# A change to a kernel

A Trainium2 kernel in Tile. Each change is traced through the code before it is run; then its result is given, and at the end why.

## The inputs

The reference program's inputs, by name, type and shape:

~~~text
x: float32 [64, 128, 256]
ctx_1024: float32 [64, 128, 256]
L0_attn_W_in: float32 [256, 1024]
L0_attn_conv_w: float32 [512, 1, 4]
L0_attn_conv_b: float32 [512]
L0_attn_W_x: float32 [512, 33]
L0_attn_A_log: float32 [512, 16]
L0_attn_D_skip: float32 [512]
L0_attn_W_out: float32 [512, 256]
L0_attn_gamma: float32 [256]
L0_attn_beta: float32 [256]
L0_xattn_Wq: float32 [256, 256]
L0_xattn_Wk: float32 [256, 256]
L0_xattn_Wv: float32 [256, 256]
L0_ffn_shared_gate: float32 [512, 256]
L0_ffn_shared_up: float32 [512, 256]
L0_ffn_shared_down: float32 [256, 512]
L0_ffn_gate_w: float32 [8, 256, 512]
L0_ffn_up_w: float32 [8, 256, 512]
L0_ffn_down_w: float32 [8, 512, 256]
L0_ffn_router_w: float32 [8, 256]
L0_ffn_routing_bias: float32 [8]
~~~

## The kernel

This version passes the check below. Parts that the changes do not touch are left out, as marked.

~~~python
from contextlib import ExitStack
from types import SimpleNamespace
import numpy as np
import concourse.bass as bass
import concourse.tile as tile
from concourse import mybir
from concourse._compat import with_exitstack
from concourse.masks import make_identity
F32 = mybir.dt.float32
AF = mybir.ActivationFunctionType
ALU = mybir.AluOpType
AX = mybir.AxisListType
P = 128
L = 128
D = 256
KD = D // P
DI = 512
CI = DI // P
NS = 16
TAPS = 4
NX = 2 * NS + 1
FF = 512
CF = FF // P
NE = 8
NF = NE + 1
GB = 4
T = GB * L
EPS = 1e-5
Q = 16
NQ = L // Q
NB = NQ - 1
TS = 128
# ... lines 33 to 38 stand in the diff
def _any_decay(ctx, K):
    tc, nc = K.tc, K.tc.nc
    NG = K.x.shape[0] // GB
    x, ctxT, ffn, out = K.x, K.ctxT, K.ffn, K.out
# ... lines 43 to 45 left out
    a_neg, dsk, w_out_s, wq_s, wk_s, wv_s = K.a_neg, K.dsk, K.w_out_s, K.wq_s, K.wk_s, K.wv_s
    rot_s, dec, rw, rb, bef = K.rot_s, K.dec, K.rw, K.rb, K.bef
    wstream = ctx.enter_context(tc.tile_pool(name="g_wstream", bufs=2))
    one = ctx.enter_context(tc.tile_pool(name="g_one", bufs=1))
    two = ctx.enter_context(tc.tile_pool(name="g_two", bufs=2))
    ring = ctx.enter_context(tc.tile_pool(name="g_ring", bufs=3))
    small = ctx.enter_context(tc.tile_pool(name="g_small", bufs=4))
    dram = ctx.enter_context(tc.tile_pool(name="g_dram", bufs=2, space=bass.MemoryType.DRAM))
    pm = ctx.enter_context(tc.tile_pool(name="g_pm", bufs=2, space=bass.MemoryType.PSUM))
    pg = ctx.enter_context(tc.tile_pool(name="g_pg", bufs=2, space=bass.MemoryType.PSUM))
    pu = ctx.enter_context(tc.tile_pool(name="g_pu", bufs=2, space=bass.MemoryType.PSUM))
    pd = ctx.enter_context(tc.tile_pool(name="g_pd", bufs=2, space=bass.MemoryType.PSUM))
    const = ctx.enter_context(tc.tile_pool(name="g_decays", bufs=1))
    NDA = 4
    da = []
    for i in range(NDA):
        t = const.tile([P, 2, GB, L], F32, name=f"da{i}")
        nc.gpsimd.memset(t[:, :, :, 0:1], 0.0)
        da.append(t)
    def layernorm(dst, src):
        mv = small.tile([P, GB, 2], F32, name="mv")
        for b in range(GB):
            st = small.tile([P, nc.vector.BN_STATS_DIM], F32, name="st")
            nc.vector.bn_stats(st, src[:, b, :])
            nc.vector.bn_aggr(mv[:, b, :], st)
# ... lines 71 to 75 left out
        for b in range(GB):
            nc.vector.tensor_scalar(
                dst[:, b, :], src[:, b, :], mv[:, b, 0:1], rstd[:, b : b + 1],
                ALU.subtract, ALU.mult,
            )
    def transposed(dst, src, scale=None, bias=None):
        for k in range(KD):
# ... lines 83 to 91 left out
    def seqs(ap):
        return ap.rearrange("p (b l) -> p b l", l=L)
# ... lines 94 to 103 left out
    def load_x(g):
        xt = ring.tile([P, GB, D], F32, name="xt", bufs=3)
        nc.gpsimd.dma_start(out=xt, in_=x[g * GB : (g + 1) * GB].rearrange("b l d -> l b d"))
        return xt
    def front(st):
        xt = st["xt"]
        xn = one.tile([P, GB, D], F32, name="xn")
        yield from layernorm(xn, xt)
        yield
        xnT = two.tile([P, KD, T], F32, name="xnT")
# ... lines 114 to 116 left out
        xcf = xc.rearrange("p c b l -> p c (b l)")
# ... lines 118 to 139 left out
        bcs = one.tile([2 * NS, T], F32, name="bcs")
# ... lines 141 to 146 left out
        rows = dram.tile([NX, T], F32, name="rows")
# ... lines 148 to 155 left out
        up = small.tile([P, GB], F32, name="up", bufs=1)
# ... lines 157 to 161 left out
        flat = small.tile([P, GB], F32, name="flat", bufs=1)
# ... lines 163 to 180 left out
        acc = two.tile([P, CI, T], F32, name="acc")
        for c in range(CI):
            nc.scalar.activation(acc[:, c, :], xcf[:, c, :], AF.Copy, scale=dsk[:, c : c + 1])
        st.update(xnT=xnT, xcf=xcf, rows=rows, dlb=dlb, acc=acc)
    def scan(st):
        dlb3, acc = seqs(st["dlb"]), st["acc"]
        pairs = st["rows"][0 : 2 * NS, :].rearrange("(t n) l -> n t l", t=2)
        def ahead(n):
# ... lines 189 to 199 left out
        nc.vector.tensor_tensor(u, st["xcf"], st["dlb"].unsqueeze(1).to_broadcast([P, CI, T]), ALU.mult)
# ... lines 201 to 216 left out
    def after(g, st):
        xt, acc = st["xt"], st["acc"]
# ... lines 219 to 222 left out
        for c in range(CI):
            ps = pm.tile([P, T], F32, name="pm")
            project(ps, w_in_s, DI + c * P, st["xnT"])
            sz = two.tile([P, T], F32, name="sz")
# ... lines 227 to 246 left out
        def rotated(w, src, table, name):
            ev = pm.tile([P, T], F32, name="pm")
# ... lines 249 to 252 left out
            sin = rot_s[:, table + 1, :].unsqueeze(1).to_broadcast([P, GB, L])
            r = one.tile([P, 2, T], F32, name=name)
            r0, r1 = seqs(r[:, 0, :]), seqs(r[:, 1, :])
            tmp = two.tile([P, GB, L], F32, name="tmp")
# ... lines 257 to 259 left out
            tmp2 = two.tile([P, GB, L], F32, name="tmp")
# ... lines 261 to 289 left out
        x2 = two.tile([P, GB, D], F32, name="x2")
# ... lines 291 to 301 left out
    def experts(g, x2):
        SZ = KD * FF
# ... lines 304 to 308 left out
        x2T = two.tile([P, KD, T], F32, name="x2T")
# ... lines 310 to 325 left out
        eq = small.tile([P, GB, NE, NE], F32, name="eq", bufs=1)
# ... lines 327 to 359 left out
        waiting = []
        for f in range(NF):
# ... lines 362 to 364 left out
            hid = []
            for c in range(CF):
# ... lines 367 to 370 left out
                hc = ring.tile([P, T], F32, name="hc", bufs=6)
# ... lines 372 to 375 left out
                if waiting:
                    down(*waiting.pop(0))
                    yield
                    if not waiting and f + 1 < NF:
# ... lines 380 to 382 left out
            waiting = [(f, wd, hid, j) for j in range(GB // 2)]
        for job in waiting:
# ... lines 385 to 391 left out
    owed = {"side": 0.0, "moe": 0.0}
    def attend(g):
        yield from after(g, state[g])
        moe.append(experts(g, state[g]["x2"]))
    def advance(kind, gens, rate):
        owed[kind] += rate
        while owed[kind] >= 1.0 and gens:
            owed[kind] -= 1.0
            try:
                next(gens[0])
            except StopIteration:
                gens.pop(0)
        if not gens:
            owed[kind] = 0.0
    state[0]["xt"] = load_x(0)
    for _ in front(state[0]):
        pass
    side = []
    for g in range(NG):
        if g > 0:
            side.append(attend(g - 1))
        if g + 1 < NG:
            state[g + 1]["xt"] = load_x(g + 1)
            side.append(front(state[g + 1]))
        for _ in scan(state[g]):
            advance("side", side, SIDE)
            advance("moe", moe, UNITS)
        while side:
            advance("side", side, 1.0)
    side.append(attend(NG - 1))
    while side:
        advance("side", side, 1.0)
        advance("moe", moe, UNITS)
    while moe:
        advance("moe", moe, 1.0)
def shared_decay(K):
    with ExitStack() as ctx:
        _shared_decay(ctx, K)
def _shared_decay(ctx, K):
    tc, nc = K.tc, K.tc.nc
    NG = K.x.shape[0] // GB
# ... lines 433 to 435 left out
    )
    a_row, dsk, w_out_s, wq_s, wk_s, wv_s = K.a_row, K.dsk, K.w_out_s, K.wq_s, K.wk_s, K.wv_s
    rot_s, dec, rw, rb, bef = K.rot_s, K.dec, K.rw, K.rb, K.bef
    KB = NB * NS
# ... lines 440 to 445 stand in the diff
    gu = ctx.enter_context(tc.tile_pool(name="gu", bufs=3, space=bass.MemoryType.PSUM))
    chains = ExitStack()
    one = chains.enter_context(tc.tile_pool(name="one", bufs=1))
    def selected(t, pattern, base, channel, op=ALU.is_ge, fill=0.0):
        nc.gpsimd.affine_select(
            out=t, in_=t, compare_op=op, fill=fill, base=base, pattern=pattern,
            channel_multiplier=channel,
# ... lines 453 to 459 left out
    chunk = const.tile([P, NQ, Q], F32, name="chunk")
    nc.gpsimd.memset(chunk, 1.0)
    selected(chunk, [[-Q, NQ], [0, Q]], 0, 1)
    selected(chunk, [[Q, NQ], [0, Q]], Q - 1, -1)
# ... lines 464 to 466 left out
    causal = const.tile([P, NQ, Q], F32, name="causal")
    nc.vector.tensor_tensor(causal.rearrange("p j i -> p (j i)"), upto, chunkf, ALU.mult)
    place = const.tile([P, Q], F32, name="place")
    nc.vector.tensor_reduce(place, causal.rearrange("p j i -> p i j"), AX.X, ALU.add)
    halves, halvesT = [], []
    for side in range(2):
        t = const.tile([P, NB, NS], F32, name=f"half{side}")
        nc.gpsimd.memset(t, 1.0)
        b0, half = 0, L // 2
        while half >= Q:
            nb = L // (2 * half)
            v = t[:, b0 : b0 + nb, :]
            selected(v, [[-2 * half, nb], [0, NS]], -side * half, 1)
            selected(v, [[2 * half, nb], [0, NS]], side * half + half - 1, -1)
            b0, half = b0 + nb, half // 2
        halves.append(t.rearrange("p j n -> p (j n)"))
        ps = pm.tile([KB, P], F32, name="pm")
        nc.tensor.transpose(ps, halves[side], ident)
        tT = const.tile([KB, P], F32, name=f"halfT{side}")
        nc.vector.tensor_copy(tT, ps)
        halvesT.append(tT)
    a_col = const.tile([KB, 1], F32, name="a_col")
    with nc.allow_non_contiguous_dma(reason="a vector over partitions, once"):
        for j in range(NB):
            nc.sync.dma_start(out=a_col[j * NS : (j + 1) * NS, :], in_=K.a_log[0, :].unsqueeze(1))
    nc.scalar.activation(a_col, a_col, AF.Exp)
    nc.vector.tensor_scalar(a_col, a_col, -1.0, None, ALU.mult)
    SZ = KD * FF
    shared_w = const.tile([P, 3 * SZ], F32, name="shared_w")
# ... lines 496 to 498 left out
    begin = const.tile([P, NE], F32, name="begin")
    nc.gpsimd.iota(begin, pattern=[[CAP, NE]], base=-1, channel_multiplier=0,
                   allow_small_or_imprecise_dtypes=True)
    order = const.tile([P, 2, NE], F32, name="order")
    nc.vector.memset(order[:, 0, :], 0.0)
    nc.vector.memset(order[:, 1, :], 1.0)
# ... lines 505 to 515 stand in the diff
        out=xs[NE * CAP :, :].rearrange("(i p) d -> p i d", p=P),
        in_=zeros.unsqueeze(1).to_broadcast([P, NE - 1, D]),
    )
    def layernorm(dst, src):
        mv = small.tile([P, GB, 2], F32, name="mv")
        for b in range(GB):
            st = small.tile([P, nc.vector.BN_STATS_DIM], F32, name="st")
            nc.vector.bn_stats(st, src[:, b, :])
            nc.vector.bn_aggr(mv[:, b, :], st)
# ... lines 525 to 535 left out
    def transposed(dst, src, scale=None, bias=None):
        for k in range(KD):
# ... lines 538 to 540 left out
            if scale is None:
# ... lines 542 to 546 left out
    def seqs(ap):
        return ap.rearrange("p (b l) -> p b l", l=L)
    def project(ps, w, col, src):
        for k in range(KD):
            nc.tensor.matmul(
                ps, lhsT=w[:, k, col : col + P], rhs=src[:, k, :],
                start=(k == 0), stop=(k == KD - 1),
            )
    def project_rows(ps, src, w, cols):
        chunks = len(src)
# ... lines 557 to 571 stand in the diff
        xcf = xc.rearrange("p c b l -> p c (b l)")
        for c in range(CI):
            ps = pm.tile([P, T], F32, name="pm")
            project(ps, w_in_s, c * P, xnT)
            ps3 = seqs(ps)
            nc.scalar.activation(
                xcf[:, c, :], ps, AF.Identity,
# ... lines 579 to 586 left out
        nc.scalar.activation(xcf, xcf, AF.Silu)
        sz = one.tile([P, CI, T], F32, name="sz")
        for c in range(CI):
            ps = pm.tile([P, T], F32, name="pm")
            project(ps, w_in_s, DI + c * P, xnT)
            nc.scalar.activation(sz[:, c, :], ps, AF.Silu)
            yield
        pbc = pm.tile([NX, T], F32, name="pm")
        for c in range(CI):
# ... lines 596 to 602 stand in the diff
        yield
        ptk = pm.tile([P, GB, NX], F32, name="pm")
        for b in range(GB):
            nc.tensor.transpose(ptk[:, b, :], bcs[:, b * L : (b + 1) * L], ident[0:NX, 0:NX])
        tok = small.tile([P, GB, NX], F32, name="tok", bufs=1)
        nc.vector.tensor_copy(tok, ptk)
        bj = one.tile([KB, T], F32, name="bj")
        cj = one.tile([KB, T], F32, name="cj")
        for t, r in ((bj, rows[0:NS, :]), (cj, rows[NS : 2 * NS, :])):
            nc.sync.dma_start(
                out=t, in_=r.unsqueeze(0).to_broadcast([NB, NS, T])
            )
        chunks = dram.tile([NQ, GB, NS, Q], F32, name="chunks")
        for b in range(GB):
            nc.sync.dma_start(
# ... lines 618 to 624 stand in the diff
        )
        yield
        raw = small.tile([P, GB], F32, name="raw", bufs=1)
        nc.vector.tensor_copy(raw, tok[:, :, NX - 1])
# ... lines 629 to 632 left out
        up = small.tile([P, GB], F32, name="up", bufs=1)
        nc.vector.tensor_scalar(up, e, 1.0, None, ALU.add)
        lg = small.tile([P, GB], F32, name="lg", bufs=1)
        nc.scalar.activation(lg, up, AF.Ln)
        dd = small.tile([P, GB], F32, name="dd", bufs=1)
        nc.vector.tensor_scalar(dd, up, 1.0, None, ALU.subtract)
        flat = small.tile([P, GB], F32, name="flat", bufs=1)
        nc.vector.tensor_scalar(flat, dd, 0.0, None, ALU.is_equal)
        nc.vector.tensor_tensor(dd, dd, flat, ALU.add)
# ... lines 642 to 644 left out
        nc.vector.tensor_tensor(lg, lg, flat, ALU.add)
# ... lines 646 to 649 left out
        st.update(xcf=xcf, sz=sz, dl=dl, tok=tok, bj=bj, cj=cj, cq=cq)
    def scan(st):
        xcf, dl, tok, bj, cj, cq = (st[k] for k in ("xcf", "dl", "tok", "bj", "cj", "cq"))
        for t, h in ((bj, halvesT[0]), (cj, halvesT[1])):
            nc.gpsimd.tensor_tensor(seqs(t), seqs(t), h.unsqueeze(1).to_broadcast([KB, GB, L]), ALU.mult)
        d1 = small.tile([P, GB, Q], F32, name="d1", bufs=1)
        nc.vector.tensor_tensor(
            d1, dl.unsqueeze(2).to_broadcast([P, GB, Q]), place.unsqueeze(1).to_broadcast([P, GB, Q]), ALU.mult
# ... lines 658 to 664 stand in the diff
        )
        nc.scalar.activation(eq, eq, AF.Exp)
# ... lines 667 to 680 stand in the diff
        yield
        nc.vector.tensor_tensor(eq, eq, cq, ALU.mult)
        nc.vector.tensor_tensor(
            eq, eq, tok[:, :, 0:NS].unsqueeze(3).to_broadcast([P, GB, NS, Q]), ALU.mult
# ... lines 685 to 691 stand in the diff
        mtf = mt.rearrange("p b j i -> p b (j i)")
        pmt = pm.tile([P, GB, L], F32, name="pm")
        for b in range(GB):
            nc.tensor.matmul(
# ... lines 696 to 699 left out
        xd = one.tile([P, GB, DI], F32, name="xd")
        for b in range(GB):
            ps = pm.tile([P, DI], F32, name="pm")
            for c in range(CI):
# ... lines 704 to 720 stand in the diff
        xt, acc = st["xt"], st["acc"]
        cT = one.tile([P, KD, T], F32, name="cT")
        nc.gpsimd.dma_start(
            out=cT, in_=ctxT[:, g * T : (g + 1) * T].rearrange("(k p) t -> p k t", p=P)
        )
        x1 = one.tile([P, GB, D], F32, name="x1")
        for j in range(GB // 2):
            ps = pm.tile([P, 2, D], F32, name="pm")
            for i in range(2):
                b = 2 * j + i
                project_rows(
                    ps[:, i, :], [acc[:, c, b * L : (b + 1) * L] for c in range(CI)], w_out_s, slice(0, D)
                )
            nc.vector.scalar_tensor_tensor(
                x1[:, 2 * j : 2 * j + 2, :], xt[:, 2 * j : 2 * j + 2, :], 2.0, ps, ALU.mult, ALU.add
            )
        yield
        yield from layernorm(x1, x1)
        yield
        x1T = one.tile([P, KD, T], F32, name="x1T")
        transposed(x1T, x1)
        yield
        def rotated(w, src, table, name):
            ev = pm.tile([P, T], F32, name="pm")
            od = pm.tile([P, T], F32, name="pm")
            project(ev, w, 0, src)
            project(od, w, P, src)
            cos = rot_s[:, table, :].unsqueeze(1).to_broadcast([P, GB, L])
# ... lines 749 to 762 stand in the diff
        v = one.tile([P, GB, D], F32, name="v")
        for j in range(GB // 2):
            ps = pm.tile([P, 2, D], F32, name="pm")
            for i in range(2):
                b = 2 * j + i
                project_rows(
                    ps[:, i, :], [cT[:, k, b * L : (b + 1) * L] for k in range(KD)], wv_s, slice(0, D)
# ... lines 770 to 778 left out
                    pss[:, b, :],
                    lhsT=kh[:, half, b * L : (b + 1) * L], rhs=qh[:, half, b * L : (b + 1) * L],
                    start=(half == 0), stop=(half == 1),
                )
# ... lines 783 to 789 stand in the diff
                b = 2 * j + i
                nc.tensor.matmul(ps[:, i, :], lhsT=sc[:, b, :], rhs=v[:, b, :], start=True, stop=True)
            nc.vector.tensor_tensor(
                x2[:, 2 * j : 2 * j + 2, :], x1[:, 2 * j : 2 * j + 2, :], ps, ALU.add
            )
        yield
        yield from layernorm(x2, x2)
        st["x2"] = x2
    def turned(x2):
        x2T = two.tile([P, KD, T], F32, name="x2T")
        transposed(x2T, x2)
        return x2T
    def route(g, st):
        x2 = st["x2"]
        x2T = turned(x2)
        yield
        pr = pm.tile([P, GB, NE], F32, name="pm")
        for b in range(GB):
            project_rows(
                pr[:, b, :], [x2T[:, k, b * L : (b + 1) * L] for k in range(KD)], rw, slice(0, NE)
            )
        pb = small.tile([P, GB, NE], F32, name="pb", bufs=1)
        nc.vector.tensor_tensor(pb, pr, rb.unsqueeze(1).to_broadcast([P, GB, NE]), ALU.add)
# ... lines 813 to 816 left out
        pj = pb.unsqueeze(2).to_broadcast([P, GB, NE, NE])
        pe = pb.unsqueeze(3).to_broadcast([P, GB, NE, NE])
        gt = small.tile([P, GB, NE, NE], F32, name="gt", bufs=1)
        eq = small.tile([P, GB, NE, NE], F32, name="same", bufs=1)
        nc.vector.tensor_tensor(gt, pj, pe, ALU.is_gt)
        nc.vector.tensor_tensor(eq, pj, pe, ALU.is_equal)
        nc.vector.tensor_tensor(
            eq.rearrange("p b e j -> p b (e j)"), eq.rearrange("p b e j -> p b (e j)"),
            bef.rearrange("p e j -> p (e j)").unsqueeze(1).to_broadcast([P, GB, NE * NE]), ALU.mult,
        )
        nc.vector.tensor_tensor(gt, gt, eq, ALU.add)
        rank = small.tile([P, GB, NE], F32, name="rank", bufs=1)
        nc.vector.tensor_reduce(rank, gt, AX.X, ALU.add)
# ... lines 830 to 835 left out
        nc.vector.tensor_tensor(count, pre[:, GB - 1, :], sel[:, GB - 1, :], ALU.add)
        pc = pm.tile([P, GB, NE], F32, name="pm")
        pcf = pc.rearrange("p b e -> p (b e)")
        nc.tensor.matmul(pcf, lhsT=upto, rhs=sel.rearrange("p b e -> p (b e)"), start=True, stop=False)
# ... lines 840 to 846 stand in the diff
        )
        ad = small.tile([P, GB, NE], F32, name="ad", bufs=1)
        nc.vector.tensor_tensor(ad, pc, begin.unsqueeze(1).to_broadcast([P, GB, NE]), ALU.add)
        ma = small.tile([P, GB, 2, NE], F32, name="ma", bufs=1)
        nc.vector.tensor_tensor(ma, mk, ad.unsqueeze(2).to_broadcast([P, GB, 2, NE]), ALU.mult)
        at = small.tile([P, GB, 2], F32, name="at", bufs=1)
        nc.vector.tensor_reduce(at, ma, AX.X, ALU.add)
        nc.vector.tensor_copy(index[:, here, :], at)
        for b in range(GB):
            for k in range(2):
                nc.gpsimd.indirect_dma_start(
                    out=xs, in_=x2[:, b, :], in_offset=None,
                    out_offset=bass.IndirectOffsetOnAxis(ap=index[:, g * GB + b, k : k + 1], axis=0),
                )
        yield
        nc.vector.tensor_tensor(ma, mk, pb.unsqueeze(2).to_broadcast([P, GB, 2, NE]), ALU.mult)
        wk2 = small.tile([P, GB, 2], F32, name="wk2", bufs=1)
        nc.vector.tensor_reduce(wk2, ma, AX.X, ALU.add)
        tot = small.tile([P, GB], F32, name="tot", bufs=1)
        nc.vector.tensor_reduce(tot, wk2, AX.X, ALU.add)
        nc.vector.reciprocal(tot, tot)
        nc.vector.tensor_tensor(
            weight[:, here, :], wk2, tot.unsqueeze(2).to_broadcast([P, GB, 2]), ALU.mult
        )
        if g >= NG - DEFERRED:
            nc.sync.dma_start(out=x2_rows[g], in_=x2.rearrange("p b d -> p (b d)"))
        st["x2T"] = x2T
    def shared(x2, x2T):
        wg = shared_w[:, 0:SZ].rearrange("p (k i) -> p k i", k=KD)
        wu = shared_w[:, SZ : 2 * SZ].rearrange("p (k i) -> p k i", k=KD)
        wd = shared_w[:, 2 * SZ :].rearrange("p (c h) -> p c h", c=CF)
        hid = []
        for c in range(CF):
            psg = gu.tile([P, T], F32, name="gu")
# ... lines 881 to 892 stand in the diff
                b = 2 * j + i
                project_rows(ps[:, i, :], [h[:, b * L : (b + 1) * L] for h in hid], wd, slice(0, D))
            nc.vector.tensor_tensor(
                x2s[:, 2 * j : 2 * j + 2, :], x2[:, 2 * j : 2 * j + 2, :], ps, ALU.add
            )
            yield
        return x2s
    def early_shared(g, st):
# ... lines 901 to 975 stand in the diff
            new = nc.sync.value_load(entry[:, 2:3], min_val=0, max_val=1)
            nc.sync.dma_start(
                out=weights[i % NW], in_=ffn[bass.ds(e, 1)].rearrange("o p n -> (o p) n"),
                cond=(new != 0), bounds_check="skip_entire_dma",
            )
            r = nc.sync.value_load(entry[:, 1:2], min_val=0, max_val=xs.shape[0] - TS)
            nc.sync.dma_start(out=t[:, 0:D], in_=xs[bass.ds(r, TS), :])
            return t
        def hidden(i, t):
            w = weights[i % NW]
            wg = w[:, 0:SZ].rearrange("p (k i) -> p k i", k=KD)
            wu = w[:, SZ : 2 * SZ].rearrange("p (k i) -> p k i", k=KD)
# ... lines 988 to 994 stand in the diff
            psu = gu.tile([P, CF, TS], F32, name="gu")
            for ps, w2 in ((psg, wg), (psu, wu)):
# ... lines 997 to 1003 stand in the diff
        def down(i, hc):
# ... lines 1005 to 1023 stand in the diff
        for b in range(GB):
            s = g * GB + b
            for k in range(2):
                y = late.tile([P, D], F32, name="picked", bufs=6)
                nc.gpsimd.indirect_dma_start(
                    out=y, out_offset=None, in_=ys,
                    in_offset=bass.IndirectOffsetOnAxis(ap=index[:, s, k : k + 1], axis=0),
                )
                nc.vector.scalar_tensor_tensor(
                    x2s[:, b, :], y, weight[:, s, k : k + 1], x2s[:, b, :], ALU.mult, ALU.add
                )
            yield
# ... lines 1036 to 1059 stand in the diff
    def second_half(g, st):
# ... lines 1061 to 1073 stand in the diff
        else:
# ... lines 1075 to 1102 stand in the diff
    tc: tile.TileContext,
    x: bass.AP,
    ctxT: bass.AP,
    w_in: bass.AP,
    conv_w: bass.AP,
    conv_b: bass.AP,
    w_x: bass.AP,
    a_log: bass.AP,
    d_skip: bass.AP,
    w_out: bass.AP,
    gamma: bass.AP,
    beta: bass.AP,
    wq: bass.AP,
    wk: bass.AP,
    wv: bass.AP,
    ffn: bass.AP,
    router: bass.AP,
    rbias: bass.AP,
    rot: bass.AP,
    decay: bass.AP,
    before: bass.AP,
    out: bass.AP,
):
    nc = tc.nc
    const = ctx.enter_context(tc.tile_pool(name="const", bufs=1))
    a_neg = const.tile([P, CI, NS], F32, name="a_neg")
    a_row = const.tile([P, NS], F32, name="a_row")
# ... lines 1130 to 1133 left out
    flag = const.tile([1, 1], mybir.dt.int32, name="flag")
    other = const.tile([P, CI, NS], F32, name="other")
    others = const.tile([P, 1], F32, name="others")
    nc.vector.tensor_tensor(other, a_neg, a_row.unsqueeze(1).to_broadcast([P, CI, NS]), ALU.not_equal)
    nc.vector.tensor_reduce(others, other.rearrange("p k n -> p (k n)"), AX.X, ALU.add)
    with tc.tile_pool(name="pflag", bufs=1, space=bass.MemoryType.PSUM) as pflag:
        ps = pflag.tile([1, 1], F32, name="ps")
        nc.tensor.matmul(ps, lhsT=others, rhs=ones, start=True, stop=True)
# ... lines 1142 to 1146 left out
    def chunked(src, cols, name):
        k = src.shape[0] // P
# ... lines 1149 to 1164 left out
    dsk = column(d_skip, "dsk")
# ... lines 1166 to 1178 left out
    K = SimpleNamespace(
# ... lines 1180 to 1188 left out
def _shape_constants():
# ... lines 1190 to 1195 left out
    sin, cos = np.sin(ang), np.cos(ang)
# ... lines 1197 to 1199 left out
    before = (np.arange(NE)[None, :] < np.arange(NE)[:, None]).astype(np.float32).ravel()
    return rot, decay, before
def kernel(**inputs):
# ... lines 1203 to 1205 left out
    def rows(w):
# ... lines 1207 to 1214 left out
    rot, decay, before = _shape_constants()
# ... lines 1216 to 1239 left out
    for name, v in given.items():
        v = np.ascontiguousarray(v)
        arrays[f"in_{name}_dram"] = v
        args.append(
            nc.dram_tensor(f"in_{name}_dram", v.shape, mybir.dt.from_np(v.dtype), kind="ExternalInput").ap()
        )
    args.append(nc.dram_tensor("out_0_dram", a["x"].shape, F32, kind="ExternalOutput").ap())
# ... lines 1247 to 1250 left out
~~~

## The check

Each version is built for the chip and then run in the instruction-level simulator with its race detector on. The run must end, and the outputs must be finite and agree with the reference within bounds. A version can fail by a data race, a semaphore race, a deadlock, NaN or inf, wrong values, a read of memory that it has not written, or a refusal by the build. The simulator fills memory that was never written with NaN and refuses most reads of bytes that still belong to an earlier tile. Tile gives a tile its slot at its first write; tiles of one tag take their slots in the order in which the code first writes them, while other ready work may be reordered; a deadlock over slots is found when the kernel is built.

## Change 1, to the kernel above

~~~diff
--- before.py
+++ after.py
@@ -33,6 +33,9 @@
 NT = 2 * 64 * L // TS + NE - 1
 CAP = 64 * L + TS
 NW = 3
+BATCHES = [(4, 0, 25), (8, 25, 32), (12, 57, 32), (16, 89, NT - 89)]
+MOST = max(n for _, _, n in BATCHES)
+DEFERRED = 9
 def any_decay(K):
     with ExitStack() as ctx:
         _any_decay(ctx, K)
@@ -440,6 +443,7 @@
     const = ctx.enter_context(tc.tile_pool(name="masks", bufs=1))
     two = ctx.enter_context(tc.tile_pool(name="two", bufs=2))
     ring = ctx.enter_context(tc.tile_pool(name="ring", bufs=3))
+    tiles = ctx.enter_context(tc.tile_pool(name="tiles", bufs=2))
     small = ctx.enter_context(tc.tile_pool(name="small", bufs=4))
     dram = ctx.enter_context(tc.tile_pool(name="dram", bufs=2, space=bass.MemoryType.DRAM))
     pm = ctx.enter_context(tc.tile_pool(name="pm", bufs=5, space=bass.MemoryType.PSUM))
@@ -505,11 +509,31 @@
     count = const.tile([P, NE], F32, name="count")
     nc.vector.memset(count, 0.0)
     index = const.tile([P, NG * GB, 2], mybir.dt.int32, name="index")
-    choice = const.tile([P, NG * GB, 2, NE], F32, name="choice")
     weight = const.tile([P, NG * GB, 2], F32, name="weight")
     x2_rows = dram.tile([NG, P, GB * D], F32, name="x2_rows", bufs=1)
     xs = dram.tile([NE * CAP + (NE - 1) * TS, D], F32, name="xs", bufs=1)
     ys = dram.tile([NT * TS, D], F32, name="ys", bufs=1)
+    begin1 = const.tile([P, NE], F32, name="begin1")
+    nc.vector.tensor_scalar(begin1, begin, 1.0, None, ALU.add)
+    behind0 = const.tile([P, NE], F32, name="behind0")
+    nc.gpsimd.iota(behind0, pattern=[[CAP, NE]], base=0, channel_multiplier=1,
+                   allow_small_or_imprecise_dtypes=True)
+    number = const.tile([1, MOST], F32, name="number")
+    nc.gpsimd.iota(number, pattern=[[1, MOST]], base=0, channel_multiplier=0,
+                   allow_small_or_imprecise_dtypes=True)
+    done = [const.tile([P, NE], F32, name=f"done{k}") for k in range(len(BATCHES))]
+    nc.vector.memset(done[0], 0.0)
+    ex = const.tile([1, NW + NT], F32, name="ex")
+    nc.vector.memset(ex[:, 0:NW], -1.0)
+    what = const.tile([1, NT, 3], mybir.dt.int32, name="what")
+    bounds = const.tile([P, NE, len(BATCHES)], F32, name="bounds")
+    moves = const.tile([P, NE, len(BATCHES)], F32, name="moves")
+    known = [0]
+    weights = []
+    for i in range(NW):
+        t = const.tile([P, 3 * SZ], F32, name=f"routed_w{i}")
+        nc.gpsimd.memset(t, 0.0)
+        weights.append(t)
     zeros = const.tile([P, D], F32, name="zeros")
     nc.vector.memset(zeros, 0.0)
     nc.sync.dma_start(
@@ -557,15 +581,15 @@
         for k in range(chunks):
             nc.tensor.matmul(ps, lhsT=src[k], rhs=w[:, k, cols], start=(k == 0), stop=(k == chunks - 1))
     def load_x(g):
-        xt = ring.tile([P, GB, D], F32, name="xt", bufs=3)
+        xt = ring.tile([P, GB, D], F32, name="xt", bufs=2)
         nc.gpsimd.dma_start(out=xt, in_=x[g * GB : (g + 1) * GB].rearrange("b l d -> l b d"))
         return xt
     def front(st):
         xt = st["xt"]
-        xn = one.tile([P, GB, D], F32, name="xn")
+        xn = one.tile([P, GB, D], F32, name="xn", tag="xn")
         yield from layernorm(xn, xt)
         yield
-        xnT = one.tile([P, KD, T], F32, name="xnT")
+        xnT = one.tile([P, KD, T], F32, name="xnT", tag="xnT")
         transposed(xnT, xn, gam, bet)
         yield
         xc = one.tile([P, CI, GB, L], F32, name="xc")
@@ -596,7 +620,7 @@
             nc.tensor.matmul(
                 pbc, lhsT=w_x_s[:, c, :], rhs=xcf[:, c, :], start=(c == 0), stop=(c == CI - 1)
             )
-        bcs = one.tile([NX, T], F32, name="bcs")
+        bcs = one.tile([NX, T], F32, name="bcs", tag="bcs")
         nc.scalar.copy(bcs, pbc)
         rows = dram.tile([2 * NS, T], F32, name="rows")
         nc.sync.dma_start(out=rows, in_=bcs[0 : 2 * NS, :])
@@ -618,7 +642,7 @@
                 out=chunks[:, b, :, :].rearrange("j n i -> n j i"),
                 in_=bcs[NS : 2 * NS, b * L : (b + 1) * L].rearrange("n (j i) -> n j i", i=Q),
             )
-        cq = one.tile([P, GB, NS, Q], F32, name="cq")
+        cq = one.tile([P, GB, NS, Q], F32, name="cq", tag="xnT")
         nc.sync.dma_start(
             out=cq.rearrange("p b n i -> p (b n i)"),
             in_=chunks.rearrange("j b n i -> j (b n i)").unsqueeze(1).to_broadcast([NQ, Q, GB * NS * Q]),
@@ -658,7 +682,7 @@
         )
         pin = pm.tile([P, GB, Q], F32, name="pm")
         nc.tensor.matmul(pin.rearrange("p b i -> p (b i)"), lhsT=after_in, rhs=d1.rearrange("p b i -> p (b i)"), start=True, stop=True)
-        eq = one.tile([P, GB, NS, Q], F32, name="eq")
+        eq = one.tile([P, GB, NS, Q], F32, name="eq", tag="xn")
         nc.vector.tensor_tensor(
             eq, pin.unsqueeze(2).to_broadcast([P, GB, NS, Q]),
             a_row.unsqueeze(1).unsqueeze(3).to_broadcast([P, GB, NS, Q]), ALU.mult,
@@ -667,14 +691,14 @@
         yield
         pof = pm.tile([KB, T], F32, name="pm")
         for side, m in enumerate((later, upto)):
-            dm = two.tile([P, GB, L], F32, name="dm")
+            dm = one.tile([P, GB, L], F32, name="dm", tag="dm")
             nc.vector.tensor_tensor(
                 dm, dl.unsqueeze(2).to_broadcast([P, GB, L]), m.unsqueeze(1).to_broadcast([P, GB, L]), ALU.mult
             )
             nc.tensor.matmul(
                 pof, lhsT=halves[side], rhs=dm.rearrange("p b l -> p (b l)"), start=(side == 0), stop=(side == 1)
             )
-        eb = one.tile([KB, T], F32, name="eb")
+        eb = one.tile([KB, T], F32, name="eb", tag="bcs")
         nc.scalar.activation(eb, pof, AF.Exp, scale=a_col)
         nc.vector.tensor_tensor(bj, bj, eb, ALU.mult)
         nc.vector.tensor_tensor(cj, cj, eb, ALU.mult)
@@ -685,7 +709,7 @@
         )
         gq = small.tile([P, GB, Q], F32, name="gq", bufs=1)
         nc.vector.tensor_reduce(gq, eq.rearrange("p b n i -> p b i n"), AX.X, ALU.add)
-        mt = one.tile([P, GB, NQ, Q], F32, name="mt")
+        mt = one.tile([P, GB, NQ, Q], F32, name="mt", tag="dm")
         nc.vector.tensor_tensor(
             mt, gq.unsqueeze(2).to_broadcast([P, GB, NQ, Q]), causal.unsqueeze(1).to_broadcast([P, GB, NQ, Q]), ALU.mult
         )
@@ -704,17 +728,18 @@
                 nc.tensor.transpose(ps[:, c * P : (c + 1) * P], xcf[:, c, b * L : (b + 1) * L], ident)
             nc.scalar.activation(xd[:, b, :], ps, AF.Copy, scale=dl[:, b : b + 1])
             yield
-        acc = one.tile([P, CI, T], F32, name="acc")
+        acc = st["sz"]
         for c in range(CI):
             ps = pm.tile([P, GB, L], F32, name="pm")
             for b in range(GB):
                 nc.tensor.matmul(
                     ps[:, b, :], lhsT=xd[:, b, c * P : (c + 1) * P], rhs=mtf[:, b, :], start=True, stop=True
                 )
+            y = one.tile([P, T], F32, name="y")
             nc.vector.scalar_tensor_tensor(
-                acc[:, c, :], xcf[:, c, :], dsk[:, c : c + 1], ps.rearrange("p b l -> p (b l)"), ALU.mult, ALU.add
-            )
-            nc.vector.tensor_tensor(acc[:, c, :], acc[:, c, :], st["sz"][:, c, :], ALU.mult)
+                y, xcf[:, c, :], dsk[:, c : c + 1], ps.rearrange("p b l -> p (b l)"), ALU.mult, ALU.add
+            )
+            nc.vector.tensor_tensor(acc[:, c, :], acc[:, c, :], y, ALU.mult)
             yield
         st["acc"] = acc
     def after(g, st):
@@ -749,14 +774,13 @@
             sin = rot_s[:, table + 1, :].unsqueeze(1).to_broadcast([P, GB, L])
             r = one.tile([P, 2, T], F32, name=name)
             r0, r1 = seqs(r[:, 0, :]), seqs(r[:, 1, :])
-            tmp = two.tile([P, GB, L], F32, name="tmp")
+            tmp = one.tile([P, GB, L], F32, name="tmp")
             nc.vector.tensor_tensor(r0, seqs(ev), cos, ALU.mult)
             nc.vector.tensor_tensor(tmp, seqs(od), sin, ALU.mult)
             nc.vector.tensor_tensor(r0, r0, tmp, ALU.subtract)
-            tmp2 = two.tile([P, GB, L], F32, name="tmp")
             nc.vector.tensor_tensor(r1, seqs(od), cos, ALU.mult)
-            nc.vector.tensor_tensor(tmp2, seqs(ev), sin, ALU.mult)
-            nc.vector.tensor_tensor(r1, r1, tmp2, ALU.add)
+            nc.vector.tensor_tensor(tmp, seqs(ev), sin, ALU.mult)
+            nc.vector.tensor_tensor(r1, r1, tmp, ALU.add)
             return r
         kh = rotated(wk_s, cT, 2, "kh")
         yield
@@ -783,7 +807,7 @@
         sc = one.tile([P, GB, L], F32, name="sc")
         nc.vector.tensor_tensor(sc, pss, dec.unsqueeze(1).to_broadcast([P, GB, L]), ALU.mult)
         yield
-        x2 = ring.tile([P, GB, D], F32, name="x2", bufs=3)
+        x2 = ring.tile([P, GB, D], F32, name="x2", bufs=2)
         for j in range(GB // 2):
             ps = pm.tile([P, 2, D], F32, name="pm")
             for i in range(2):
@@ -840,7 +864,7 @@
         nc.tensor.matmul(pcf, lhsT=ones, rhs=pre.rearrange("p b e -> p (b e)"), start=False, stop=True)
         yield
         here = slice(g * GB, (g + 1) * GB)
-        mk = choice[:, here, :, :]
+        mk = small.tile([P, GB, 2, NE], F32, name="mk", bufs=1)
         nc.vector.tensor_tensor(
             mk, rank.unsqueeze(2).to_broadcast([P, GB, 2, NE]),
             order.unsqueeze(1).to_broadcast([P, GB, 2, NE]), ALU.is_equal,
@@ -881,12 +905,12 @@
             project(psg, wg, c * P, x2T)
             psu = gu.tile([P, T], F32, name="gu")
             project(psu, wu, c * P, x2T)
-            hc = ring.tile([P, T], F32, name="hc", bufs=5)
+            hc = ring.tile([P, T], F32, name="hc", bufs=4)
             nc.scalar.activation(hc, psg, AF.Silu)
             nc.vector.tensor_tensor(hc, hc, psu, ALU.mult)
             hid.append(hc)
             yield
-        x2s = two.tile([P, GB, D], F32, name="x2s")
+        x2s = two.tile([P, GB, D], F32, name="x2s", bufs=1)
         for j in range(GB // 2):
             ps = gu.tile([P, 2, D], F32, name="gu")
             for i in range(2):
@@ -901,75 +925,102 @@
         x2s = yield from shared(st["x2"], st["x2T"])
         nc.sync.dma_start(out=x2_rows[g], in_=x2s.rearrange("p b d -> p (b d)"))
     def load_rows(g):
-        t = ring.tile([P, GB, D], F32, name="x2", bufs=3)
+        t = ring.tile([P, GB, D], F32, name="x2", bufs=2)
         nc.sync.dma_start(out=t.rearrange("p b d -> p (b d)"), in_=x2_rows[g])
         return t
-    def tile_list():
+    def tile_list(k):
+        groups, first, n = BATCHES[k]
+        last = k == len(BATCHES) - 1
+        d = done[k]
         pn = pm.tile([P, NE], F32, name="pm")
         nc.tensor.matmul(pn, lhsT=ones, rhs=count, start=True, stop=True)
-        behind = const.tile([P, NE], F32, name="behind")
-        nc.vector.tensor_tensor(behind, pn, behind0, ALU.add)
-        behind_i = const.tile([P, NE], mybir.dt.int32, name="behind_i")
-        nc.vector.tensor_copy(behind_i, behind)
-        for e in range(NE):
-            nc.gpsimd.indirect_dma_start(
-                out=xs, in_=zeros, in_offset=None,
-                out_offset=bass.IndirectOffsetOnAxis(ap=behind_i[:, e : e + 1], axis=0),
-            )
-        up = const.tile([P, NE], F32, name="up_n")
-        nc.vector.tensor_scalar(up, pn, float(TS - 1), None, ALU.add)
-        nt_i = const.tile([P, NE], mybir.dt.int32, name="nt_i")
-        nc.vector.tensor_copy(nt_i, up)
+        if last:
+            behind = small.tile([P, NE], F32, name="behind", bufs=1)
+            nc.vector.tensor_tensor(behind, pn, behind0, ALU.add)
+            behind_i = small.tile([P, NE], mybir.dt.int32, name="behind_i", bufs=1)
+            nc.vector.tensor_copy(behind_i, behind)
+            for e in range(NE):
+                nc.gpsimd.indirect_dma_start(
+                    out=xs, in_=zeros, in_offset=None,
+                    out_offset=bass.IndirectOffsetOnAxis(ap=behind_i[:, e : e + 1], axis=0),
+                )
+        def tiny(name, shape=(P, NE)):
+            return small.tile(list(shape), F32, name=name, bufs=1)
+        nt_f = tiny("nt_f")
+        nc.vector.tensor_scalar(nt_f, pn, float(TS - 1) if last else 0.0, None, ALU.add)
+        nt_i = small.tile([P, NE], mybir.dt.int32, name="nt_i", bufs=1)
+        nc.vector.tensor_copy(nt_i, nt_f)
         nc.vector.tensor_scalar(nt_i, nt_i, TS.bit_length() - 1, None, ALU.arith_shift_right)
-        nt = const.tile([P, NE], F32, name="nt")
-        nc.vector.tensor_copy(nt, nt_i)
-        cum2 = const.tile([P, NE, NE], F32, name="cum2")
+        upto_e = tiny("upto_e")
+        nc.vector.tensor_copy(upto_e, nt_i)
+        nt = tiny("nt")
+        nc.vector.tensor_tensor(nt, upto_e, d, ALU.subtract)
+        cum2 = tiny("cum2", (P, NE, NE))
         nc.vector.tensor_tensor(cum2, bef, nt.unsqueeze(1).to_broadcast([P, NE, NE]), ALU.mult)
-        cum0 = const.tile([P, NE], F32, name="cum0")
+        cum0 = tiny("cum0")
         nc.vector.tensor_reduce(cum0, cum2, AX.X, ALU.add)
-        cum = const.tile([1, NE], F32, name="cum")
+        lo = bounds[:, :, k]
+        nc.vector.scalar_tensor_tensor(lo, d, float(TS), begin1, ALU.mult, ALU.add)
+        nc.vector.tensor_scalar(cum2[:, 0, :], cum0, float(TS), float(TS * first), ALU.mult, ALU.add)
+        nc.vector.tensor_tensor(moves[:, :, k], cum2[:, 0, :], lo, ALU.subtract)
+        if not last:
+            more = tiny("more")
+            nc.vector.tensor_scalar(more, cum0, -1.0, float(n), ALU.mult, ALU.add)
+            nc.vector.tensor_scalar(more, more, 0.0, None, ALU.max)
+            nc.vector.tensor_tensor(more, more, nt, ALU.min)
+            nc.vector.tensor_tensor(done[k + 1], d, more, ALU.add)
+        cum = tiny("cum", (1, NE))
         nc.vector.tensor_tensor(cum, cum0[0:1], nt[0:1], ALU.add)
-        skip = const.tile([1, NE], F32, name="skip")
-        nc.vector.tensor_scalar(skip, nt[0:1], -float(TS), float(CAP), ALU.mult, ALU.add)
-        ge = const.tile([1, NT, NE], F32, name="ge")
+        skip = tiny("skip", (1, NE))
+        nc.vector.tensor_scalar(skip, upto_e[0:1], -float(TS), float(CAP), ALU.mult, ALU.add)
+        nc.vector.scalar_tensor_tensor(
+            skip[:, 0 : NE - 1], d[0:1, 1:NE], float(TS), skip[:, 0 : NE - 1], ALU.mult, ALU.add
+        )
+        ge = small.tile([1, MOST, NE], F32, name="ge", bufs=1)[:, 0:n, :]
         nc.vector.tensor_tensor(
-            ge, number.unsqueeze(2).to_broadcast([1, NT, NE]), cum.unsqueeze(1).to_broadcast([1, NT, NE]), ALU.is_ge
-        )
-        ex = const.tile([1, NT + NW], F32, name="ex")
-        nc.vector.memset(ex[:, 0:NW], -1.0)
-        nc.vector.tensor_reduce(ex[:, NW:], ge, AX.X, ALU.add)
-        nc.vector.tensor_scalar(ex, ex, float(NE - 1), None, ALU.min)
-        nc.vector.tensor_tensor(ge, ge, skip.unsqueeze(1).to_broadcast([1, NT, NE]), ALU.mult)
-        row = const.tile([1, NT], F32, name="row")
+            ge, number[:, 0:n].unsqueeze(2).to_broadcast([1, n, NE]),
+            cum.unsqueeze(1).to_broadcast([1, n, NE]), ALU.is_ge,
+        )
+        mine = ex[:, NW + first : NW + first + n]
+        nc.vector.tensor_reduce(mine, ge, AX.X, ALU.add)
+        nc.vector.tensor_scalar(mine, mine, float(NE - 1), None, ALU.min)
+        nc.vector.tensor_tensor(ge, ge, skip.unsqueeze(1).to_broadcast([1, n, NE]), ALU.mult)
+        row = small.tile([1, MOST], F32, name="row", bufs=1)[:, 0:n]
         nc.vector.tensor_reduce(row, ge, AX.X, ALU.add)
-        nc.vector.scalar_tensor_tensor(row, number, float(TS), row, ALU.mult, ALU.add)
-        what = const.tile([1, NT, 3], mybir.dt.int32, name="what")
-        nc.vector.tensor_scalar(what[:, :, 0], ex[:, NW:], 1.0, None, ALU.add)
-        nc.vector.tensor_copy(what[:, :, 1], row)
-        nc.vector.tensor_tensor(what[:, :, 2], ex[:, NW:], ex[:, 0:NT], ALU.not_equal)
-        move = const.tile([P, NE], F32, name="move")
-        nc.vector.tensor_scalar(move, cum0, float(TS), -1.0, ALU.mult, ALU.add)
-        nc.vector.tensor_tensor(move, move, begin, ALU.subtract)
-        moved = late.tile([P, NG * GB, 2, NE], F32, name="moved")
-        for k in range(2):
+        nc.vector.scalar_tensor_tensor(row, number[:, 0:n], float(TS), row, ALU.mult, ALU.add)
+        start = tiny("start", (1, 1))
+        nc.vector.tensor_scalar(start, d[0:1, 0:1], float(TS), None, ALU.mult)
+        wh = what[:, first : first + n, :]
+        nc.vector.tensor_scalar(wh[:, :, 0], mine, 1.0, None, ALU.add)
+        nc.vector.tensor_scalar(wh[:, :, 1], row, start, None, ALU.add)
+        nc.vector.tensor_tensor(wh[:, :, 2], mine, ex[:, first : first + n], ALU.not_equal)
+        known[0] = first + n
+    def places():
+        n = NE * len(BATCHES)
+        step = small.tile([P, n], F32, name="step", bufs=1)
+        flat = moves.rearrange("p e k -> p (e k)")
+        nc.vector.tensor_copy(step[:, 0:1], flat[:, 0:1])
+        nc.vector.tensor_tensor(step[:, 1:], flat[:, 1:], flat[:, 0 : n - 1], ALU.subtract)
+        low = bounds.rearrange("p e k -> p (e k)")
+        for g in range(NG):
+            here = slice(g * GB, (g + 1) * GB)
+            m = GB * 2
+            was = small.tile([P, m], F32, name="was", bufs=1)
+            nc.vector.tensor_copy(was, index[:, here, :].rearrange("p b k -> p (b k)"))
+            over = small.tile([P, m, n], F32, name="over", bufs=1)
             nc.vector.tensor_tensor(
-                moved[:, :, k, :], choice[:, :, k, :],
-                move.unsqueeze(1).to_broadcast([P, NG * GB, NE]), ALU.mult,
-            )
-        by = late.tile([P, NG * GB, 2], F32, name="by")
-        nc.vector.tensor_reduce(by, moved, AX.X, ALU.add)
-        was = late.tile([P, NG * GB, 2], F32, name="was")
-        nc.vector.tensor_copy(was, index)
-        nc.vector.tensor_tensor(index, was, by, ALU.add)
-        return what
-    def routed(what):
-        weights = []
-        for i in range(NW):
-            t = late.tile([P, 3 * SZ], F32, name=f"routed_w{i}")
-            nc.gpsimd.memset(t, 0.0)
-            weights.append(t)
+                over, was.unsqueeze(2).to_broadcast([P, m, n]), low.unsqueeze(1).to_broadcast([P, m, n]), ALU.is_ge
+            )
+            nc.vector.tensor_tensor(over, over, step.unsqueeze(1).to_broadcast([P, m, n]), ALU.mult)
+            by = small.tile([P, m], F32, name="by", bufs=1)
+            nc.vector.tensor_reduce(by, over, AX.X, ALU.add)
+            nc.vector.tensor_tensor(
+                index[:, here, :].rearrange("p b k -> p (b k)"), was, by, ALU.add
+            )
+            yield
+    def routed():
         def fetch(i):
-            t = late.tile([P, D + 4], F32, name="rows_in", bufs=3)
+            t = tiles.tile([P, D + 4], F32, name="rows_in", bufs=3)
             entry = t[0:1, D : D + 3].bitcast(mybir.dt.int32)
             nc.gpsimd.tensor_copy(entry, what[:, i, :])
             e = nc.sync.value_load(entry[:, 0:1], min_val=1, max_val=NE)
@@ -988,7 +1039,7 @@
             ps = pm.tile([P, KD, TS], F32, name="pm")
             for k in range(KD):
                 nc.tensor.transpose(ps[:, k, :], t[:, k * P : (k + 1) * P], ident)
-            tT = late.tile([P, KD, TS], F32, name="rows_T", bufs=3)
+            tT = tiles.tile([P, KD, TS], F32, name="rows_T", bufs=2)
             nc.scalar.copy(tT, ps)
             yield
             psg = gu.tile([P, CF, TS], F32, name="gu")
@@ -997,7 +1048,7 @@
                 for c in range(CF):
                     project(ps[:, c, :], w2, c * P, tT)
                 yield
-            hc = late.tile([P, CF, TS], F32, name="hid", bufs=3)
+            hc = tiles.tile([P, CF, TS], F32, name="hid", bufs=2)
             nc.scalar.activation(hc, psg, AF.Silu)
             nc.vector.tensor_tensor(hc, hc, psu, ALU.mult)
             return hc
@@ -1005,19 +1056,17 @@
             wd = weights[i % NW][:, 2 * SZ :].rearrange("p (c h) -> p c h", c=CF)
             ps = pm.tile([P, D], F32, name="pm")
             project_rows(ps, [hc[:, c, :] for c in range(CF)], wd, slice(0, D))
-            y = late.tile([P, D], F32, name="rows_out", bufs=3)
+            y = tiles.tile([P, D], F32, name="rows_out", bufs=2)
             nc.scalar.copy(y, ps)
             nc.sync.dma_start(out=ys[i * TS : (i + 1) * TS, :], in_=y)
-        ahead = [fetch(i) for i in range(2)]
-        waiting = None
+        ahead, waiting = [], None
         for i in range(NT):
-            t = ahead.pop(0)
-            hc = yield from hidden(i, t)
+            while len(ahead) < 3 and i + len(ahead) < known[0]:
+                ahead.append(fetch(i + len(ahead)))
+            hc = yield from hidden(i, ahead.pop(0))
             if waiting:
                 down(*waiting)
             waiting = (i, hc)
-            if i + 2 < NT:
-                ahead.append(fetch(i + 2))
             yield
         down(*waiting)
     def combine(g, x2s):
@@ -1036,24 +1085,18 @@
         o = late.tile([P, GB, D], F32, name="o", bufs=2)
         yield from layernorm(o, x2s)
         nc.sync.dma_start(out=out[g * GB : (g + 1) * GB].rearrange("b l d -> l b d"), in_=o)
-    number = const.tile([1, NT], F32, name="number")
-    nc.gpsimd.iota(number, pattern=[[1, NT]], base=0, channel_multiplier=0,
-                   allow_small_or_imprecise_dtypes=True)
-    behind0 = const.tile([P, NE], F32, name="behind0")
-    nc.gpsimd.iota(behind0, pattern=[[CAP, NE]], base=0, channel_multiplier=1,
-                   allow_small_or_imprecise_dtypes=True)
-    DEFERRED = 7
     def weave(main, steps, *others):
-        owed = [0.0] * len(others)
+        owed, left = [0.0] * len(others), [n for _, n in others]
         for _ in main:
             for i, (gen, n) in enumerate(others):
                 owed[i] += n / steps
-                while owed[i] >= 1.0:
+                while owed[i] >= 1.0 and left[i]:
                     owed[i] -= 1.0
+                    left[i] -= 1
                     next(gen, None)
-        for gen, _ in others:
-            for _ in gen:
-                pass
+        for (gen, _), n in zip(others, left):
+            for _ in range(n):
+                next(gen, None)
     def first_half(st):
         yield from front(st)
         yield from scan(st)
@@ -1061,13 +1104,25 @@
         yield from after(g, st)
         yield
         yield from route(g, st)
+        for k, (groups, _, _) in enumerate(BATCHES):
+            if groups == g + 1:
+                tile_list(k)
+    ALL = 1 << 10
     states = [{} for _ in range(NG)]
+    rows = routed()
+    per_tick = {}
+    for k, (groups, first, n) in enumerate(BATCHES[:-1]):
+        ticks = range(groups + 1, BATCHES[k + 1][0] + 1)
+        for j, t in enumerate(ticks):
+            per_tick[t] = n * (j + 1) // len(ticks) - n * j // len(ticks)
     for g in range(NG + 1):
         others = []
         if g > 0:
-            others.append((second_half(g - 1, states[g - 1]), 20))
+            others.append((second_half(g - 1, states[g - 1]), 28))
         if 1 < g and g - 2 < NG - DEFERRED:
-            others.append((early_shared(g - 2, states[g - 2]), 7))
+            others.append((early_shared(g - 2, states[g - 2]), 8))
+        if g in per_tick:
+            others.append((rows, 4 * per_tick[g]))
         if g < NG:
             states[g]["xt"] = load_x(g)
             weave(first_half(states[g]), 30, *others)
@@ -1075,28 +1130,28 @@
             weave(iter(range(30)), 30, *others)
     chains.close()
     late = ctx.enter_context(tc.tile_pool(name="late", bufs=1))
-    deferred = list(range(NG - DEFERRED, NG))
     def late_shared(g):
         x2 = load_rows(g)
         x2T = turned(x2)
         yield
-        return (yield from shared(x2, x2T))
-    what = tile_list()
-    done = {}
-    def run_shared(g):
-        done[g] = yield from late_shared(g)
-    for _ in routed(what):
+        sums.append((g, (yield from shared(x2, x2T))))
+    deferred = list(range(NG - DEFERRED, NG))
+    sums = []
+    for _ in late_shared(deferred.pop(0)):
         pass
-    sums = list(range(NG - DEFERRED))
-    for g in deferred:
-        jobs = [(combine(h, load_rows(h)), 7) for h in sums[: 2 if g != deferred[-1] else 1]]
-        del sums[: len(jobs)]
-        weave(run_shared(g), 7, *jobs)
-        for _ in combine(g, done[g]):
-            pass
-    for h in sums:
-        for _ in combine(h, load_rows(h)):
-            pass
+    weave(rows, 4 * BATCHES[-1][2], (places(), ALL))
+    sums += [(g, None) for g in range(NG - DEFERRED)]
+    def all_sums():
+        while sums:
+            g, x2s = sums.pop(0)
+            yield from combine(g, load_rows(g) if x2s is None else x2s)
+    def all_shared():
+        for g in deferred:
+            yield from late_shared(g)
+    adding = all_sums()
+    weave(all_shared(), 8 * len(deferred), (adding, 5 * NG - 12))
+    for _ in adding:
+        pass
 @with_exitstack
 def decoder_layer(
     ctx: ExitStack,
~~~

### Trace

1. The diff, in order.
 - Constants: BATCHES, MOST, DEFERRED 7 to 9. New pool `tiles`.
 - `choice` goes. New const tiles: begin1, done, bounds, moves and three `routed_w`; behind0, ex and what are only made earlier, and number is made earlier with MOST entries instead of NT.
 - `xt` and ring tag `x2` go from 3 buffers to 2. In pool `one`, tags are shared: xn/eq, xnT/cq, bcs/eb, dm/mt.
 - `acc` becomes `st["sz"]`, with a new `y`. `tmp` is reused. `mk` becomes a small tile.
 - `hc` goes from 5 to 4, `x2s` from 2 to `bufs=1`.
 - `tile_list(k)` works per batch. `places()` is new. `routed()` fetches earlier.
 - `weave` has budgets. Routed tiles run during the groups. The tail is rewritten around `all_sums` and `all_shared`.

2. Constants. NT = 2*64*128/128 + 7 = 135, so the batches hold 25, 32, 32 and 46 tiles, and MOST = 46. After 4 groups there are 4*4*128*2 = 4096 pairs. The floors over 8 experts sum to at least (4096 - 8*127)/128 = 24.06, so at least 25 full tiles. After 8 and 12 groups the bounds are 57 and 89, which match the offsets. Every early batch can be filled.

3. Row formula in `tile_list`. For expert e, the row is d0*TS + j*TS plus the sum over e' < e of (CAP - upto*TS + d[e'+1]*TS). That equals e*CAP + TS*(j - earlier nt + d[e]), the next unprocessed tile of e. In the last batch S >= 128 - 89 = 39. A surplus tile has j - S at most 6, so it reads inside the 7*TS zero rows after NE*CAP. No access goes out of bounds. `done[k+1]` is written by batch k before batch k+1 reads it.

4. Shared tags in `one`. xnT is last read by the `sz` projections, before `cq` is first written. xn is read by `transposed` before `eq`. bcs is read by its DMAs and transposes before `eb`. The two `dm` trips and `mt` follow each other through the matmuls. The next group's front comes after this group's scan in code order. These close.

5. `acc = st["sz"]`: can sz(g+1) be written before `after(g)` reads acc(g)? `second_half` is owed 28/30 per tick, so it first runs at tick 2. That first call traces all `project_rows` of acc before its first yield. sz is reached only after the yields around `layernorm`, `transposed` and the convolution loop. The release can come, so this closes.

6. `x2` with 2 buffers in the group loop. x2(g) is written in round g+1 and last read by `early_shared(g)` in round g+2. That generator yields 4 + 2 times and needs 7 calls; it gets 8. x2(g+2) is written in round g+3. This closes. Some yields of `second_half` are in omitted lines, so its 28 calls cannot be counted here.

7. Budget of `rows`. `hidden` yields 1 + 2 times and the loop once, so 4 per tile. Rounds 5 to 8 run 25 tiles, 9 to 12 run 32, and 13 to 16 run 32. Each list is made by the end of rounds 4, 8, 12 and 16. `ahead.pop(0)` never meets an empty list.

8. Weights ring, NW = 3. Does `fetch` overwrite weights that are still needed? Trip 0 fetches 0, 1 and 2. Trip 1 has `ahead` = [1, 2], so it fetches 3 into `weights[0]`, then runs `hidden(1)`, and only then `down(0)`, which reads `weights[0][:, 2 * SZ :]`. In the old code `fetch(i + 2)` came after `down(i-1)`. The DMA is conditional on ex[6] != ex[3], the experts of tiles 3 and 0. At every expert change between tiles i-3 and i it does write, and Tile orders that write before the read. `down` then uses another expert's matrix. These would be finite wrong values, if the kernel is built and runs.

9. Tail: sequence of the sums. NG = 16, so `deferred` is 7 to 15. `late_shared(7)` leaves (7, x2s) in `sums`. Groups 0 to 6 are added with None. `all_sums` pops from the front: c7, c0, ..., c6, and only then c8. Each later `late_shared` appends its x2s at the end.

10. Does the single `x2s` slot survive this? `x2s = two.tile([P, GB, D], F32, name="x2s", bufs=1)` is written in `shared` and then read and updated by `combine`. x2s(8) is last accessed in c8. x2s(9) therefore waits for the whole of c8. That alone needs c8 to run ahead of the final adds of shared(9), so c8's own needs must be checked.

11. What c8 needs: `picked` slots. Tag `picked` is first written in code order, so all gathers of c0 to c6 come before c8's. Each of c0 to c6 works in place on `load_rows(g)`, which has ring tag `x2` with 2 slots. `late_shared` loads through the same tag.

12. Order of the `x2` loads. `late_shared` yields 1 + 4 + 2 = 7 times, and `all_shared` has no yield between groups. L(8) is at tick 1, L(9) at tick 8, L(10) at tick 15 and L(11) at tick 22. `adding` gets 5*16 - 12 = 68 calls over 64 steps, about 1.06 per tick, so at tick 15 it has had about 15. A combine has 4 yields in its loop plus those of `layernorm`, so about three combines have been traced: c7, c0 and c1, perhaps the start of c2. Thus L(c3) comes after L(10) in code order.

13. The slots by hand. L(9) takes one x2 slot; shared(9)'s final add reads it and writes x2s(9), which waits for c8, so that slot stays held. c1, and c2 if it precedes L(10), use the other slot and release it. L(10) then takes it. It is held until x2s(10), which follows x2s(9). L(c3) finds both slots held by L(9) and L(10). So c3 cannot start, `picked` for c3 to c6 is not written, c8's `picked` cannot be first written, and x2s(8) is never released. The cycle is x2s(9) → c8 → picked of c3 → x2 slot → shared(9) → x2s(9).

14. Can reordering open the cycle? Other ready work may move, but within tags `x2`, `x2s` and `picked` the first writes keep code order. The `gu` PSUM pool closes it further: shared(9)'s two output tiles wait for the blocked adds, so one of 3 buffers is left for shared(10), which needs two. The old tail called `combine(g, done[g])` right after each shared result, with two `x2s` buffers.

15. Space: the routed weights add 36 KiB and `tiles` about 11 KiB to the group phase, against about 42 KiB removed. The total cannot be formed from the printed lines.

16. Weighing. The weights overwrite in step 8 would give wrong values, but only in a run. The slot cycle of steps 9 to 14 follows from the code order alone and is met when the kernel is built, so it comes first. The forecast is a deadlock over slots.

Verdict before the run: it deadlocks (chance of passing: 3 in 100).

### Result

The version deadlocked.

~~~text
DeadlockException: Deadlock detected!
Tile picked_17468 (needed by I-17471, InstDMACopy from kernel.py::1077) is waiting for a slot of tag 'picked' (without tag= or offset=, a tile's tag is its name) of pool 'late' (bufs=6); all of that tag's slots are held by picked_17420, picked_17425, picked_17430, picked_17435, picked_17449, picked_17454.
Tile x2_17418 (needed by I-17419, InstDMACopy from kernel.py::929) is waiting for a slot of tag 'x2' (without tag= or offset=, a tile's tag is its name) of pool 'ring' (bufs=2); all of that tag's slots are held by x2_17210, x2_17369.
Tile x2s_17328 (needed by I-17338, InstTensorTensor from kernel.py::919) is waiting for a slot of tag 'x2s' (without tag= or offset=, a tile's tag is its name) of pool 'two' (bufs=1); all of that tag's slots are held by x2s_17162.
Tile gu_17535 (needed by I-17536, InstMatmult from kernel.py::582) is waiting for a slot of tag 'gu' (without tag= or offset=, a tile's tag is its name) of pool 'gu' (bufs=3); all of that tag's slots are held by gu_17329, gu_17349, gu_17508.
If the tiles on a line above must be live at the same time, raise bufs= for their tag or give some of them another tag.
  line 1302, in kernel: with tile.TileContext(nc) as tc:
~~~

## Trying a fix

Steps 9 to 14 found it: x2s_17328 waits for x2s_17162; x2_17418 waits behind x2_17210 and x2_17369; picked_17468 waits behind six gathers; gu_17535 is caught too. The oldest resident sum must be combined first. Step 8's overwrite is cured too: two fetches ahead.

~~~diff
--- before.py
+++ after.py
@@ -1062,5 +1062,5 @@
         ahead, waiting = [], None
         for i in range(NT):
-            while len(ahead) < 3 and i + len(ahead) < known[0]:
+            while len(ahead) < 2 and i + len(ahead) < known[0]:
                 ahead.append(fetch(i + len(ahead)))
             hc = yield from hidden(i, ahead.pop(0))
@@ -1144,5 +1144,6 @@
     def all_sums():
         while sums:
-            g, x2s = sums.pop(0)
+            at = next((i for i, (_, t) in enumerate(sums) if t is not None), 0)
+            g, x2s = sums.pop(at)
             yield from combine(g, load_rows(g) if x2s is None else x2s)
     def all_shared():
~~~

A combine that needs a fresh `x2` load now starts only when every finished `x2s` has its combine ahead of it in `picked` order, so the held `x2` slots can be released. Trip i fetches at most i + 1, whose weights slot was last read by `down` of i - 2, already traced. No buffer is added. The SBUF total and the left-out yields remain the risk, besides a fault in the batch arithmetic that only a run would show. Chance of passing: 77 in 100.

The patched version passed the check.

The run confirms that the build completes and the check's outputs agree; the patched version was not run on a chip. Taking a finished `x2s` first cures the slot cycle without a new buffer. It gives up the front-first order of `sums` and, with `len(ahead) < 2`, the third fetch ahead. The two hunks ran together, so neither is proven alone. With `c8` still queued behind `c6`, one more `x2s` buffer may only let the same cycle form a group later.

## Why change 1 failed

The deciding rule is Tile's: a slot is given at first write, in code order within a tag, and comes free only after the holder's last use. The passing kernel had two `x2s` buffers and three `x2` buffers, and ran `combine(g, done[g])` after each result. For step 8, a read sees the last write traced before it; in the passing kernel, `fetch(i + 2)` came after `down`, which protected the weights.

On a chip. The build stops while the instructions are being ordered, so no program exists and nothing reaches a chip.

The trace in hindsight. Steps 9 to 14 decided it and named the real cycle, but for the points below.

Step 13 is wrong to infer that a combine without its `x2` slot writes no `picked` tile. The blocked combine did write six, from `picked_17420` to `picked_17454`, since its gathers need no `x2` slot; the seventh waits. That the blocked combine is c3 rests, through step 12, on yields of `layernorm` that are left out. With one yield each, 14 calls precede group 10's load, and c2 is likely the one blocked.

Step 14's count of held `gu` buffers matches the message, but shared(10) does not need two buffers for its hidden projections. The waiting `gu_17535` is written at line 582, in `project_rows`, so it is an output tile, likely the second of shared(10). The `psg` and `psu` before it can pass through one buffer in turn, because the Silu frees `psg`. The wait for `gu` follows from the cycle over `x2s`, `picked` and `x2`, and is not needed to close it.

Step 8's second fault is real in the code, but no run met it, because the build of change 1 stopped first and the patched version no longer has it. Steps 6 and 15 left the 28 calls and the space total open. The patched version changes neither and passed, so both suffice for the check.

To carry over. When a change cuts the buffers of a tag and queues its consumers behind other work, check that the consumer which frees the slot needs no slot held by the producer waiting for it, following every shared tag in first-write order.
